# A change to a kernel

A Trainium2 kernel in raw Bass. Each change is traced through the code before it is run; then its result is given, and at the end why.

## The inputs

From the reference program:

~~~python
kernel_name = 'mk_cond_seq_d1_seqx_r2_7ccbf2'
~~~

The reference program's inputs, by name, type and shape:

~~~text
x: float32 [128, 128, 512]
cond_1024: float32 [128, 512]
mask_BxSxSx11_ik0: int32 [128, 128, 128, 11]
L0_cond_W_self: float32 [512, 1024]
L0_cond_b_self: float32 [512]
L0_cond_w_bias: float32 [11]
L0_cond_b_bias: float32 []
L0_cond_Wq: float32 [2, 512, 512]
L0_cond_bq: float32 [2, 512]
L0_cond_Wk: float32 [2, 512, 512]
L0_cond_bk: float32 [2, 512]
L0_cond_Wout: float32 [2, 16, 32, 512]
L0_cond_bout: float32 [2, 512]
~~~

## The kernel

This version passes the check below. Parts that the changes do not touch are left out, as marked.

~~~python
from contextlib import ExitStack
import concourse.bass as bass
from concourse import mybir
ALU = mybir.AluOpType
ACT = mybir.ActivationFunctionType
AX = mybir.AxisListType
F32 = mybir.dt.float32
F32R = mybir.dt.float32r
BF16 = mybir.dt.bfloat16
I32 = mybir.dt.int32
P = 128
Q = 32
NQ = P // Q
H = 16
DIRS = 2
KEYS = 20
NEG = -9000000000000000.0
MASKED = float(NEG)
def chunk_columns(ap, j):
    return ap.rearrange("k (p j) -> k p j", j=NQ)[:, :, j]
def due(count):
    return not (isinstance(count, int) and count <= 0)
# ... lines 23 to 34 left out
def load_half_rows(eng, v, n, par, sem):
    HB, MH = v["HB"], v["MH"]
# ... lines 37 to 43 left out
def build(nc, x, cond, adj, W_self, b_self, w_bias, b_bias, Wq, bq, Wk, bk, Wout, bout, out):
    B, N, F = x.shape
    NG = min(KEYS, N)
    L = adj.shape[3]
    C = F // P
    DH = F // H
    SCALE = 1.0 / float(DH) ** 0.5
    HC = P // DH
    KB = 32
    KBLOCKS = B // KB
    KT = KB * NG
    HB = KB // 2
    MH = NG // 2
    HALF = HB * NG
    WH = DIRS * NG
    NW = H * WH // P
    CB = 256
# ... lines 61 to 66 left out
    z_dram = nc.dram_tensor("z_dram", [2, 2, DIRS * C, NQ, B * NG], F32, kind="Internal").ap()
    c_dram = nc.dram_tensor("c_dram", [B, F], F32, kind="Internal").ap()
    with ExitStack() as whole:
        def scope(stack):
            def sb(name, shape, dt):
                return stack.enter_context(nc.sbuf_tensor(name, shape, dt))
            def sem(name):
                return stack.enter_context(nc.semaphore(name))
            return sb, sem
        sb, sem = scope(whole)
        low_banks = whole.enter_context(nc.psum_tensor("low_banks", [P, NQ, 512], F32))
        bank = [low_banks[:, i, :] for i in range(NQ)]
        bank += [whole.enter_context(nc.psum_tensor(f"bank{i}", [P, 512], F32))[:] for i in range(NQ, 8)]
# ... lines 80 to 88 left out
        v_stored = [sem(f"v_stored{i}") for i in range(4)]
        wkv_low, bk_done, bias_done = sem("wkv_low"), sem("bk_done"), sem("bias_done")
        ct_out, cq_out, stored = sem("ct_out"), sem("cq_out"), sem("c_stored")
# ... lines 92 to 98 stand in the diff
            nodes_t = sb("nodes_t", [P, C, KT], F32)
            nodes_h = sb("nodes_h", [P, C, KT], F32R)
            nodes_l = sb("nodes_l", [P, C, KT], F32R)
            wkv_h = sb("wkv_h", [P, 2 * DIRS, C, F], F32R)
# ... lines 103 to 108 stand in the diff
            ones = sb("ones", [P, P], F32R)
            with ExitStack() as first:
                prep = prepare_weights(nc, scope(first)[0], sem, bank, locals())
            with ExitStack() as second:
                keyed_stage = keys_and_values(nc, scope(second)[0], sem, bank, locals())
# ... lines 114 to 139 left out
def prepare_weights(nc, sb, sem, bank, v):
    B, F, C, CB, SCALE, HALF, MH = (v[n] for n in ("B", "F", "C", "CB", "SCALE", "HALF", "MH"))
# ... lines 142 to 144 left out
    R = F // P
# ... lines 146 to 203 left out
    WS_TURN = turns(C, lambda j: (ws_low, j + 1))
    WQ_TURN = turns(DIRS * C, lambda q: ((wq_even, wq_odd)[q % 2], q // 2 + 1))
    W2_TURN = turns(C, lambda j: ((w2_even, w2_odd)[j % 2], j // 2 + 1))
    COND_TURN, = turns(1, lambda i: (cond_out, 1))
    CT_TURN, = turns(1, lambda i: (ct_out, 1))
    CROW_TURN, = turns(1, lambda i: (crow_out, 1))
# ... lines 210 to 242 left out
        for par in range(2):
# ... lines 244 to 274 left out
        nc.vector.tensor_copy(v["ones"][:], w2t[:, 0, 0:P]).then_inc(ones_set, 1)
# ... lines 276 to 364 left out
    def tensor_program(pe):
# ... lines 366 to 368 left out
        def turn_rows(t, slot, j):
            turn_free(t)
            for r in range(R):
                mm = nc.tensor.transpose(turn_bank(t)[:, r * P:r * P + P], stage[:, slot, r, j * P:j * P + P],
# ... lines 373 to 382 left out
        def fold(n):
# ... lines 384 to 390 left out
            for j in range(C):
                mm = nc.tensor.matmul(bank[6 + n % 2][:], wqt[:, d, j, c * P:c * P + P], w1[j],
                                      start=(j == 0), stop=(j == C - 1))
            mm.then_inc(pe_fold, 1)
        def condition_query(pair):
# ... lines 396 to 400 left out
            for n in (2 * pair, 2 * pair + 1):
                d, c = n // C, n % C
                o = CB * (n % 2)
                for j in range(C):
                    mm = nc.tensor.matmul(pair_bank(pair)[:, o:o + B + 1],
# ... lines 406 to 409 left out
        for r in range(R):
            pe.wait_ge(w1_loaded[r], 16)
            for j in range(C):
                mm = nc.tensor.transpose(turn_bank(WS_TURN[j])[:, r * P:r * P + P],
# ... lines 414 to 426 left out
        for j in range(C):
            mm = nc.tensor.transpose(turn_bank(COND_TURN)[:, j * B:j * B + B], cond_rows[0:B, j * P:j * P + P],
# ... lines 429 to 435 left out
        for jo in range(C):
            for j in range(C):
                mm = nc.tensor.matmul(turn_bank(CT_TURN)[:, jo * B:jo * B + B], w2t[:, j, jo * P:jo * P + P],
# ... lines 439 to 443 left out
        for j in range(C):
            mm = nc.tensor.transpose(turn_bank(CROW_TURN)[0:B, j * P:j * P + P], cb[:, j, 0:B], identity[:])
# ... lines 446 to 458 left out
def keys_and_values(nc, sb, sem, bank, v):
    B, F, C, NG, KB, KBLOCKS, HB, MH, HALF, DH, SCALE = (v[n] for n in (
        "B", "F", "C", "NG", "KB", "KBLOCKS", "HB", "MH", "HALF", "DH", "SCALE"))
    ws_h, ws_l, wkv_h, wkv_l, cb, bk_s = (v[n] for n in ("ws_h", "ws_l", "wkv_h", "wkv_l", "cb", "bk_s"))
    HALVES = 2 * KBLOCKS
    NK = DIRS * C
    MQ = HALF // Q
    ZQ = Q // 2
    cq, bq_all, z_stored = v["cq"], v["bq_all"], v["z_stored"]
    assert MQ <= ZQ
    rows = v["rows"]
    xt, xh, xl = v["nodes_t"], v["nodes_h"], v["nodes_l"]
    ones = v["ones"]
# ... lines 472 to 476 left out
    fl = sb("kv_fl", [P, 2, C, HALF], F32R)
    kst = sb("kv_kst", [P, 2, HALF], F32)
    vst = sb("kv_vst", [P, 2, HB, Q], F32)
    vt = sb("kv_vt", [P, 4, HB, DH], F32)
    prod = sb("kv_prod", [P, 2, 2, HALF], F32)
    pt = sb("kv_pt", [P, 2 * MQ, Q], F32)
# ... lines 483 to 491 stand in the diff
    rc_done = sem("kv_rc_done")
    feat_out = sem("kv_feat_out")
# ... lines 494 to 498 left out
    k_stored, v_stored = v["k_stored"], v["v_stored"]
# ... lines 500 to 505 left out
    z_turned = sem("kv_z_turned")
    RING = 6
    SUM_SLOT = 2
    FEAT_SLOT = (4, 6, 8, 10)
    PROJ_SLOT = tuple(s for s in range(5 + 2 * NK) if s != SUM_SLOT and s not in FEAT_SLOT)
    SLOTS = len(PROJ_SLOT) + len(FEAT_SLOT) + 1
    assert (2 * SLOTS) % RING == 0 and len(PROJ_SLOT) == 2 * NK
    def slot_bank(par, slot):
        return bank[(SLOTS * par + slot) % RING][:, 0:HALF]
    def x_cols(ap, j, par):
        return ap[:, j, par * HALF:par * HALF + HALF]
    def halves(eng, body):
        def one_block(blk, last):
            first = isinstance(blk, int) and blk == 0
            body(blk, 2 * blk, 0, first, False, last)
# ... lines 521 to 526 stand in the diff
                load_half_rows(sp, v, n + 2, par, loaded[par])
            elif not last:
                sp.wait_ge(x_turned, C * HALVES)
# ... lines 530 to 554 stand in the diff
            if due(C * n):
                dve.wait_ge(rc_done, C * n)
            nc.vector.tensor_scalar(cbb[:].rearrange("p j (b h) -> p j b h", h=2),
                                    cb[:, :, bass.ds(n * HB, HB)].unsqueeze(3).to_broadcast([P, C, HB, 2]),
                                    1.0, None, ALU.mult).then_inc(cbb_ready, 1)
        def nonzero(n, par):
            dve.wait_ge(pe_sum, n + 1)
# ... lines 562 to 565 left out
        def features_out(n, par, j):
            dve.wait_ge(pe_feat, C * n + j + 1)
# ... lines 568 to 581 left out
        def constant_sums(n, p):
# ... lines 583 to 591 left out
            nc.vector.tensor_reduce(zs[:, p].rearrange("p k q -> p (k q)"), pt[:], AX.X, ALU.add).then_inc(z_summed, 1)
        def turn_constants(n):
            dve.wait_ge(z_low, n + 1)
            if due(n):
                dve.wait_ge(z_stored, 16 * 2 * NQ * n)
            nc.vector.transpose(zt[:], zz[:].bitcast(F32).rearrange("p h c k q -> p (h c k q)")
                                .rearrange("p (b i) -> p b i", i=Q)).then_inc(z_turned, 1)
        def one_half(blk, n, par, first, last, tail):
# ... lines 600 to 603 left out
            for j in range(C):
                constant_sums(n, 1 + j)
                if not last:
                    features_out(n + 1, 1 - par, j)
# ... lines 608 to 615 stand in the diff
                    dve.wait_ge(v_stored[m % 4], 64 * (2 * n + m // 4))
# ... lines 617 to 623 stand in the diff
                v["early_turn"](dve)
        nonzero(0, 0)
# ... lines 626 to 632 left out
    def gpsimd_program(pool):
        def conditions(n):
            pool.wait_ge(cbb_ready, n + 1)
            pool.wait_ge(nz_done, n + 1)
            for j in range(C):
                if due(C * (n - 1) + j + 1):
                    pool.wait_ge(feat_out, C * (n - 1) + j + 1)
                pool.tensor_tensor(rc[:, j, :].rearrange("p (m q) -> p m q", q=Q),
                                   nz[:].rearrange("p (m q) -> p m q", q=Q),
                                   cbb[:, j, :].unsqueeze(1).to_broadcast([P, MH, Q]),
                                   ALU.mult).then_inc(rc_done, 1)
# ... lines 644 to 647 left out
        def x_lows(n, par):
            for j in range(C):
# ... lines 650 to 655 stand in the diff
                pool.wait_ge(p_turned, NK * n + p - 1)
            pool.tensor_tensor(prod[:, p % 2, 1, :].rearrange("p (b m) -> p b m", m=NG),
                               kst[:, p % 2, :].rearrange("p (b m) -> p b m", m=NG),
                               cq[:, p, bass.ds(n * HB, HB)].unsqueeze(2).to_broadcast([P, HB, NG]),
                               ALU.mult).then_inc(by_condition, 1)
# ... lines 661 to 664 left out
        def one_half(blk, n, par, first, last, tail):
# ... lines 666 to 669 left out
            for j in range(C):
                by_conditions(n, 2 + j)
                if not last:
                    feature_low(n + 1, 1 - par, j)
# ... lines 674 to 684 stand in the diff
        def feature_high(n, par, j):
            act.wait_ge(feat_out, C * n + j + 1)
            if due(2 * NK * (n - 1)):
                act.wait_ge(pe_kv, 2 * NK * (n - 1))
            nc.scalar.activation(fh[:, par, j, :], fs[:, j % 2, :], ACT.Copy).then_inc(f_high, 1)
        def x_cast(n, par, j):
            act.wait_ge(x_turned, C * n + j + 1)
            act.wait_ge(pe_feat, C * (n - 1))
            nc.scalar.activation(x_cols(xh, j, par), x_cols(xt, j, par), ACT.Copy).then_inc(x_high, 1)
        def key_out(n, par, p):
            act.wait_ge(pe_kv, 2 * NK * n + p + 1)
            if due(16 * (4 * n + p // 2)):
                act.wait_ge(k_stored[p % 2], 16 * (4 * n + p // 2))
            if due(NK * n + p - 1):
                act.wait_ge(by_condition, NK * n + p - 1)
                act.wait_ge(by_bias, NK * n + p - 1)
# ... lines 701 to 716 left out
        def value_out(n, par, m):
# ... lines 718 to 724 left out
            else:
                nc.scalar.activation(vst[:, m % 2, :, 0:NG], src, ACT.Copy).then_inc(kv_out, 1)
        def one_half(blk, n, par, first, last, tail):
# ... lines 728 to 731 left out
            for j in range(C):
# ... lines 733 to 735 left out
                if not last:
                    feature_high(n + 1, 1 - par, j)
            for m in range(NK):
# ... lines 739 to 746 stand in the diff
        act.wait_ge(v["cq_out"], 2 * NK)
# ... lines 748 to 750 left out
    def tensor_program(pe):
        def free(n, par, slot, first, last):
# ... lines 753 to 765 left out
            if projected:
                pe.wait_ge(kv_out, 2 * NK * m + PROJ_SLOT.index(s) + 1)
# ... lines 768 to 771 left out
        def three(dst, wh, wl, mh, ml):
            for j in range(C):
                for k, (a, b) in enumerate(((wh, mh), (wh, ml), (wl, mh))):
# ... lines 775 to 787 stand in the diff
        def projection(n, par, p):
            m, c = p // C, p % C
            three(slot_bank(par, PROJ_SLOT[p]),
# ... lines 791 to 828 left out
def window_loop(nc, sb, sem, bank, low_banks, v):
    B, N, F, C, NG, L, DH, WH, NW = (v[n] for n in ("B", "N", "F", "C", "NG", "L", "DH", "WH", "NW"))
    ws_h, ws_l, a_rows, key_tile = (v[n] for n in ("ws_h", "ws_l", "a_rows", "key_tile"))
    identity, identity_b = v["identity"], v["identity_b"]
    PAIRS = B // 2
    AGES = 4
    WIN = 2 * AGES
    HU = H // 2
    UN = HU * NG
# ... lines 838 to 841 left out
    ZK = 4
    SLOTS = 4
    PARTS = ((0, 3), (3, 5))
    assert H * WH == NW * P and NW == 5 and AGES == 4 and N == P
    rows = sb("rows_main", [P, 2, 2 * N // Q, P], F32)
    xt = sb("xt_main", [P, C, WIN, N], F32)
    adj0 = sb("adj0", [P, EDGE * NG, L], I32)
    adj1 = sb("adj1", [EDGE * NG, N, L], I32)
    xs = sb("xs", [P, 2, F], F32)
    wb = sb("wb", [P, L], F32)
# ... lines 852 to 871 stand in the diff
    wtt = sb("wtt", [P, 2, NW, P], F32)
    vbd = sb("vbd", [P, 2, NW, SLOTS, 2 * DH], F32)
    xk = sb("xk", [P, 2, 2, F], F32)
    res = sb("res", [P, 2, 2, F], F32)
    rows_loaded = [sem("rows_loaded0"), sem("rows_loaded1")]
    key_loaded = [sem("key_loaded0"), sem("key_loaded1")]
    xs_loaded = sem("xs_loaded")
# ... lines 879 to 884 left out
    set_once = sem("set_once")
    cleared = sem("cleared")
    zc_cleared = sem("zc_cleared")
    x_turned = sem("x_turned")
    x_high = sem("x_high")
    x_low = sem("x_low")
    summed = sem("summed")
    nz_ready = sem("nz_ready")
# ... lines 893 to 895 left out
    pe_gen = sem("pe_gen")
    gen_taken = sem("gen_taken")
# ... lines 898 to 900 left out
    masked = sem("masked")
    m_done = [sem("m0_done"), sem("m1_done")]
# ... lines 903 to 905 left out
    s_added = sem("s_added")
# ... lines 907 to 918 left out
    out_taken = sem("out_taken")
    clipped = sem("clipped")
    res_ready = sem("res_ready")
    OUT, TURN = bank[6], bank[7]
# ... lines 923 to 928 stand in the diff
            self.n = 4 * k + c
            self.half = 2 * k + c // 2
            self.par = c % 2
            self.ring = 2 * (c % AGES)
        def back(self, a):
            return Pair(self.k, self.c - a)
        def real(self):
            return not isinstance(self.k, int) or 0 <= self.n < PAIRS
    def ages(t):
        return [a for a in range(AGES - 1, -1, -1) if t.back(a).real()]
    def scored(t, a):
        if isinstance(t.k, int):
            earlier = sum(len(ages(Pair(0, u))) for u in range(t.n))
            return earlier + len([o for o in ages(t) if o >= a])
        return 4 * t.n - 2 - a
    def has_window(t):
        return not isinstance(t.k, int) or 0 <= t.n < PAIRS + AGES - 1
# ... lines 946 to 956 stand in the diff
    def edge_group(t):
        return (t.n + 2) // 2 if isinstance(t.k, int) else 2 * t.k + (t.c + 2) // 2
    def has_edges(g):
        return not isinstance(g, int) or 0 <= g < EG
# ... lines 961 to 983 left out
    def load_keys(sp, t):
        d, hh = unit(t)
        o = C * d + 2 * hh
        lo, hi = window(t)
# ... lines 988 to 1004 left out
    def early_loads(sp):
# ... lines 1006 to 1009 left out
    def late_loads(sp):
        sp.dma_start(wb[:], v["w_bias"].partition_broadcast(P)).then_inc(edge_consts, 16)
        sp.dma_start(bb[:], v["b_bias"].partition_broadcast(P)).then_inc(edge_consts, 16)
# ... lines 1013 to 1016 left out
    def nonzero_rows(dve, p):
        dve.wait_ge(summed, 2 * p.n + 2)
        if p.back(4).real():
            dve.wait_ge(c_scaled, 2 * (p.n - 4) + 2)
            dve.wait_ge(pe_e, p.n - 3)
        nc.vector.tensor_scalar(nzf[:, p.ring:p.ring + 2], sums[:], 0.0, None, ALU.not_equal).then_inc(nz_ready, 1)
        spread = nzm[:, p.c % AGES, 0:2 * ZK].rearrange("p (b z) -> p b z", z=ZK)
        nc.vector.tensor_scalar(spread[:, :, 2:ZK], sums[:].unsqueeze(2).to_broadcast([P, 2, 2]), 0.0, None,
                                ALU.not_equal).then_inc(nz_ready, 1)
    def shape_of(d):
        return edges[d].shape[0], edges[d].shape[1]
# ... lines 1028 to 1033 stand in the diff
                                wb[0:R, :].unsqueeze(1).to_broadcast([R, X, L]), ALU.mult).then_inc(weighed, 1)
    def total_and_mask(dve, g, d):
# ... lines 1036 to 1042 stand in the diff
            if due(g):
                dve.wait_ge(mask_set, 2 * g)
            o = m0s[:].rearrange("p b m -> p (b m)")
        else:
# ... lines 1047 to 1061 stand in the diff
        sp.wait_ge(summed, 2)
        load_sum_rows(sp, Pair(0, 1))
    def load_constants(sp, p):
        for b in range(2):
            o = (2 * p.n + b) * NG
            sp.dma_start(zc[ZK * b:ZK * b + ZK, p.c % AGES, b, :].bitcast(F32).rearrange("k (h m) -> k h m", m=NG),
                         v["z_dram"][:, :, :, :, bass.ds(o, NG)].rearrange("e h p r m -> (e h) (p r) m")
# ... lines 1069 to 1079 stand in the diff
                         res[:, p.par, b, :]).then_inc(out_stored[p.par], 16)
        def slot(t):
            done, due4 = t.back(4), t.back(2)
            n = t.back(-2)
# ... lines 1084 to 1094 stand in the diff
                load_rows(sp, n)
            if t.c % 2 == 0:
                g = edge_group(t)
                if has_edges(g) and due(g):
# ... lines 1099 to 1108 left out
            if due4.real():
                if due(2 * (due4.n - 1)):
# ... lines 1111 to 1116 stand in the diff
                                 vv[lo:hi].rearrange("r b e -> r (b e)")).then_inc(vbd_loaded[due4.par], 16)
            if done.real():
                store(done, 1)
            if due4.real():
                if due(2 * (due4.n - 1)):
                    sp.wait_ge(res_ready, 2 * (due4.n - 1))
                sp.dma_start(xk[:, due4.par],
                             v["x"][bass.ds(2 * due4.n, 2)].rearrange("b n f -> n b f")).then_inc(xk_loaded[due4.par], 16)
            if n.real() and due(n.n - 1):
                sp.wait_ge(summed, 2 * n.n)
                load_sum_rows(sp, n)
            if due4.real():
                if due(2 * (due4.n - 1)):
                    sp.wait_ge(out_stored[due4.par], 32 * due4.half)
                sp.dma_start(res[:, due4.par].rearrange("p b f -> p (b f)"),
                             v["c_dram"][bass.ds(2 * due4.n, 2)].rearrange("(a b) f -> a (b f)", a=1)
                             .to_broadcast([P, 2 * F])).then_inc(c_loaded[due4.par], 16)
        slots(sp, slot, -1)
# ... lines 1135 to 1144 stand in the diff
            d, hh = unit(t)
            dve.wait_ge(pe_s, n)
            if a == 0:
                if p.back(4).real():
# ... lines 1149 to 1151 left out
            nc.vector.tensor_tensor(
# ... lines 1153 to 1155 left out
                ALU.add).then_inc(s_added, 1)
        def logits(p, b):
            return sc[:, p.ring + b, :].rearrange("p (h m) -> p h m", m=NG)
        def maxima(t, b):
            p = t.back(3)
            dve.wait_ge(s_added, scored(t, 3))
            nc.vector.tensor_reduce(mx[:, b, :], logits(p, b), AX.X, ALU.max).then_inc(mx_ready, 1)
        def denominators(p, b):
            n = 2 * p.n + b
            dve.wait_ge(e_ready, n + 1)
            nc.vector.tensor_reduce(sm[:, b, :], logits(p, b), AX.X, ALU.add).then_inc(sum_ready, 1)
            dve.wait_ge(sum_ready, n + 1)
            nc.vector.reciprocal(rs[:, b, :], sm[:, b, :]).then_inc(rs_ready, 1)
        def take_out(p, b):
# ... lines 1170 to 1176 stand in the diff
            if soft.real():
                add_masks(t, 3)
                maxima(t, 0)
                maxima(t, 1)
            if t.back(2).real():
# ... lines 1182 to 1188 left out
            if t.back(1).real():
                add_masks(t, 1)
            if nxt.real():
                if not (isinstance(nxt.k, int) and nxt.n == 0):
                    dve.wait_ge(rows_loaded[nxt.par], 16 * NQ * (nxt.half + 1))
# ... lines 1194 to 1210 stand in the diff
        return bank[4 + n][:, 0:2 * UN]
    def gpsimd_program(pool):
        pool.wait_ge(v["kv_out"], 4 * DIRS * C * v["KBLOCKS"])
        pool.memset(zc[:, 0].bitcast(F32), 0.0).then_inc(zc_cleared, 1)
        pool.memset(zc[:, 1:AGES].bitcast(F32), 0.0).then_inc(zc_cleared, 1)
        for s in v["k_stored"]:
            pool.wait_ge(s, 16 * DIRS * C * v["KBLOCKS"])
        for s in v["v_stored"]:
            pool.wait_ge(s, 32 * DIRS * C * v["KBLOCKS"])
        pool.memset(vbd[:], 0.0).then_inc(cleared, 1)
        def low(p, b):
            n = 2 * p.n + b
            pool.wait_ge(x_high, n + 1)
            pool.tensor_tensor(xl[:, :, b, :], xt[:, :, p.ring + b, :], xh[:, :, b, :].bitcast(F32),
                               ALU.subtract).then_inc(x_low, 1)
# ... lines 1226 to 1245 left out
        def slot(t):
            soft, late = t.back(3), t.back(4)
# ... lines 1248 to 1261 left out
    def scalar_program(act):
        def high(p, b):
            n = 2 * p.n + b
            if p.back(1).real():
                act.wait_ge(pe_self, n - 1)
                act.wait_ge(x_low, n - 1)
            nc.scalar.activation(xh[:, :, b, :], xt[:, :, p.ring + b, :], ACT.Copy).then_inc(x_high, 1)
        def scale_condition(p, b):
            if b == 0:
                act.wait_ge(c_loaded[p.par], 16 * (p.half + 1))
            nc.scalar.activation(res[:, p.par, b, :], res[:, p.par, b, :], ACT.Copy,
                                 scale=nzf[:, p.ring + b:p.ring + b + 1]).then_inc(c_scaled, 1)
# ... lines 1274 to 1283 stand in the diff
            nc.scalar.activation(s, s, ACT.Exp).then_inc(e_ready, 1)
        def weights_out(p, b, part):
            n = 2 * p.n + b
            if p.back(1).real():
                act.wait_ge(pe_out, n - 1)
            act.wait_ge((pe_ta, pe_tb)[part], n + 1)
# ... lines 1290 to 1301 stand in the diff
        def place_masks(t):
# ... lines 1303 to 1309 stand in the diff
            soft, late, nxt = t.back(3), t.back(4), t.back(-1)
            if late.real():
                clip(late, 0)
# ... lines 1313 to 1325 left out
            if late.real():
                clip(late, 1)
# ... lines 1328 to 1335 stand in the diff
                weights_out(soft, 0, 0)
                weights_out(soft, 0, 1)
            if t.c % 2 == 0 and t.real():
                place_masks(t)
            if has_window(nxt):
                keys_out(nxt, 2)
            if nxt.real():
                flags_out(nxt)
        slots(act, slot, -1)
# ... lines 1345 to 1362 stand in the diff
        def scores(t, a):
            p = t.back(a)
            n = scored(t, a)
            d, hh = unit(t)
            o = C * d + 2 * hh
# ... lines 1368 to 1374 stand in the diff
                pe.wait_ge(zc_loaded[p.par], 32 * (p.half + 1))
            if due(n - 2):
                pe.wait_ge(s_added, n - 2)
            nc.tensor.matmul(s_bank(t, a).rearrange("p (b x) -> p b x", b=2), flags[:, p.c % AGES, :], zu,
                             start=True, stop=False)
            for b in range(2):
                w = 2 * (AGES - 1 - a) + b
                dst = s_bank(t, a)[:, b * UN:b * UN + UN].rearrange("p (c r m) -> p c r m", c=2, r=NQ)
                for j in range(C):
                    mm = nc.tensor.matmul(dst, xt[:, j, p.ring + b, :],
                                          kx[:, t.par, :, 2 * j:2 * j + 2, w * NG:w * NG + NG]
                                          .rearrange("p r c m -> p c r m"), start=False, stop=(b == 1 and j == C - 1))
            mm.then_inc(pe_s, 1)
# ... lines 1388 to 1400 stand in the diff
            n = 2 * p.n + b
            pe.wait_ge(wt_ready, n + 1)
            if part == 1:
                pe.wait_ge(wtt_ready, 2 * n + 1)
            elif due(n):
                pe.wait_ge(wtt_ready, 2 * n)
            lo, hi = PARTS[part]
            for c in range(lo, hi):
                mm = nc.tensor.transpose(TURN[:, (c - lo) * P:(c - lo) * P + P], wt[:, b, c * P:c * P + P], identity[:])
            mm.then_inc((pe_ta, pe_tb)[part], 1)
        def values(p, b):
            n = 2 * p.n + b
# ... lines 1413 to 1430 stand in the diff
                pe.wait_ge(e_out, t.n + 1 if t.real() else PAIRS)
                turn_weights(late, 1, 0)
            if t.back(2).real():
                scores(t, 2)
            if late.real():
                turn_weights(late, 1, 1)
            if has_window(nxt):
                if t.c % 2 == 1 and t.back(1).real():
                    pe.wait_ge(mask_set, 2 * (t.back(1).half + 1))
# ... lines 1440 to 1444 left out
            if has_window(nxt):
                generate(nxt, 1)
            if soft.real():
                self_features(soft, 0, range(0, 2))
# ... lines 1449 to 1454 stand in the diff
                generate(nxt, 2)
            if nxt.real():
                if soft.real():
                    pe.wait_ge(wtt_ready, 2 * (2 * soft.n + 1))
                elif due(nxt.n):
                    pe.wait_ge(e_out, nxt.n)
# ... lines 1461 to 1473 stand in the diff
    import numpy as np
    import concourse.bacc as bacc
# ... lines 1476 to 1488 left out
~~~

## The check

Each version is built for the chip and then run in the instruction-level simulator with its race detector on. The run must end, and the outputs must be finite and agree with the reference within bounds. A version can fail by a data race, a semaphore race, a deadlock, NaN or inf, wrong values, a read of memory that it has not written, or a refusal by the build. The simulator fills memory that was never written with NaN and refuses most reads of bytes that still belong to an earlier tile.

## Change 1, to the kernel above

~~~diff
--- before.py
+++ after.py
@@ -92,7 +92,8 @@
         kv_out = sem("kv_out")
         z_stored = sem("z_stored")
         with ExitStack() as third:
-            windowed, early_loads, late_loads, first_loads, early_turn, early_mask = window_loop(nc, scope(third)[0], sem, bank, low_banks, locals())
+            (windowed, early_loads, late_loads, first_loads, first_constants, early_turn, early_weights, early_mask,
+             early_flags, early_sums, early_clear) = window_loop(nc, scope(third)[0], sem, bank, low_banks, locals())
         with ExitStack() as keyed:
             sb, _ = scope(keyed)
             rows = sb("rows", [P, NG, P], F32)
@@ -103,6 +104,7 @@
             wkv_l = sb("wkv_l", [P, 2 * DIRS, C, F], F32R)
             cb = sb("cb", [P, C, B + 1], F32)
             bk_s = sb("bk_s", [P, DIRS * C], F32)
+            chunk_sum = sb("chunk_sum", [P, HALF], F32)
             cq = sb("cq", [P, DIRS * C, B], F32)
             bq_all = sb("bq_all", [P, DIRS * C], F32)
             v_bias = sb("v_bias", [P, C], F32)
@@ -483,9 +485,11 @@
     zs = sb("kv_zs", [P, NK, 2, MQ], F32)
     zz = sb("kv_zz", [P, 2, NK, 2, ZQ], F32R)
     zt = sb("kv_zt", [P, NK * 4 * ZQ // Q, Q], F32)
+    chunk_sum = v["chunk_sum"]
     loaded, x_turned, x_high, x_low = v["kv_loaded"], v["kv_turned"], v["kv_high"], v["kv_low"]
     pads_set = sem("kv_pads_set")
     pe_sum = sem("kv_pe_sum")
+    chunks_added = sem("kv_chunks_added")
     nz_done = sem("kv_nz_done")
     cbb_ready = sem("kv_cbb_ready")
     pe_feat = sem("kv_pe_feat")
@@ -521,6 +525,13 @@
             body(blk, 2 * blk + 1, 1, False, last, last)
         blocks(eng, KBLOCKS, one_block)
     def sync_program(sp):
+        def store_constants(n):
+            sp.wait_ge(z_turned, n + 1)
+            for r in range(NQ):
+                for e in range(2):
+                    o = Q * r + ZQ * e
+                    sp.dma_start(v["z_dram"][e, :, :, r, bass.ds(n * HALF, HALF)]
+                                 .rearrange("h p (q i) -> q (h p) i", i=Q), zt[o:o + MQ]).then_inc(z_stored, 16)
         def one_half(blk, n, par, first, last, tail):
             if not tail:
                 sp.wait_ge(x_turned, C * (n + 1))
@@ -530,25 +541,23 @@
                 for s in k_stored:
                     sp.wait_ge(s, 16 * C)
                 v["early_loads"](sp)
-            if last:
                 sp.wait_ge(pe_feat, C * HALVES)
                 sp.wait_ge(f_low, C * HALVES)
                 v["late_loads"](sp)
             for m in range(NK):
                 d, c = m // C, m % C
+                if last and m == NK - 1:
+                    v["first_constants"](sp)
                 sp.wait_ge(v_turned, NK * n + m + 1)
                 for k in range(NQ):
                     sp.dma_start(v["v_dram"][NQ * c + k, d, :, bass.ds(n * HB, HB), :],
                                  vt[Q * k:Q * k + NG, m % 4]).then_inc(v_stored[m % 4], 16)
+                if last and m == 3:
+                    store_constants(n)
             if last:
                 v["first_loads"](sp)
-            sp.wait_ge(z_turned, n + 1)
-            for r in range(NQ):
-                for e in range(2):
-                    o = Q * r + ZQ * e
-                    sp.dma_start(v["z_dram"][e, :, :, r, bass.ds(n * HALF, HALF)]
-                               .rearrange("h p (q i) -> q (h p) i", i=Q),
-                                 zt[o:o + MQ]).then_inc(z_stored, 16)
+            else:
+                store_constants(n)
         halves(sp, one_half)
     def vector_program(dve):
         def pick_condition(n):
@@ -608,8 +617,6 @@
             constant_sums(n, 5)
             if not tail:
                 turn_x(blk + 1, n + 2, par)
-            if last:
-                v["early_mask"](dve)
             for m in range(NK):
                 dve.wait_ge(kv_out, 2 * NK * n + NK + m + 1)
                 if due(64 * (2 * n + m // 4)):
@@ -617,7 +624,16 @@
                 nc.vector.transpose(vt[:, m % 4], vst[:, m % 2]).then_inc(v_turned, 1)
                 if m < 2:
                     constant_sums(n, 6 + m)
-            turn_constants(n)
+                if last and m == 3:
+                    turn_constants(n)
+                if last and m == 4:
+                    v["early_weights"](dve)
+                if last and m == 5:
+                    v["early_mask"](dve)
+            if last:
+                v["early_flags"](dve)
+            else:
+                turn_constants(n)
             if tail and not last:
                 dve.wait_ge(pe_feat, C * HALVES)
                 dve.wait_ge(x_low, C * HALVES)
@@ -650,6 +666,15 @@
                 pool.wait_ge(x_high, C * n + j + 1)
                 pool.tensor_tensor(x_cols(xl, j, par), x_cols(xt, j, par), x_cols(xh, j, par).bitcast(F32),
                                    ALU.subtract).then_inc(x_low, 1)
+        def add_chunks(n, par):
+            pool.wait_ge(x_turned, C * n + C)
+            if due(n):
+                pool.wait_ge(pe_sum, n)
+            for j in range(1, C):
+                if j > 1:
+                    pool.wait_ge(chunks_added, (C - 1) * n + j - 1)
+                pool.tensor_tensor(chunk_sum[:], x_cols(xt, 0, par) if j == 1 else chunk_sum[:], x_cols(xt, j, par),
+                                   ALU.add).then_inc(chunks_added, 1)
         def by_conditions(n, p):
             pool.wait_ge(kv_out, 2 * NK * n + p + 1)
             if due(NK * n + p - 1):
@@ -674,11 +699,17 @@
             by_conditions(n, 6)
             by_conditions(n, 7)
             if not tail:
+                add_chunks(n + 2, par)
                 x_lows(n + 2, par)
+            elif not last:
+                pool.wait_ge(pe_feat, C * HALVES)
+                v["early_clear"](pool)
             constants_low(n)
+        add_chunks(0, 0)
         conditions(0)
         for j in range(C):
             feature_low(0, 0, j)
+        add_chunks(1, 1)
         pool.wait_ge(v["cq_out"], 2 * NK)
         halves(pool, one_half)
     def scalar_program(act):
@@ -739,8 +770,10 @@
                 value_out(n, par, m)
                 if m < C and not tail:
                     x_cast(n + 2, par, m)
-                if m == 5:
+                if m == (2 if last else 5):
                     constants_high(n)
+            if tail and not last:
+                v["early_sums"](act)
         for j in range(C):
             feature_high(0, 0, j)
         act.wait_ge(v["bk_done"], 1)
@@ -775,13 +808,12 @@
                     mm = nc.tensor.matmul(dst, a(j), b(j), start=(j == 0 and k == 0), stop=(j == C - 1 and k == 2))
             return mm
         def sums(n, par):
-            pe.wait_ge(x_low, C * n + C)
-            for j in range(C):
-                for k, part in enumerate((xh, xl)):
-                    mm = nc.tensor.matmul(slot_bank(1 - par, SUM_SLOT), ones[:], x_cols(part, j, par),
-                                          start=(j == 0 and k == 0), stop=(j == C - 1 and k == 1))
-            mm.then_inc(pe_sum, 1)
+            pe.wait_ge(chunks_added, (C - 1) * (n + 1))
+            nc.tensor.matmul(slot_bank(1 - par, SUM_SLOT), ones[:].bitcast(F32), chunk_sum[:],
+                             start=True, stop=True).then_inc(pe_sum, 1)
         def features(n, par, jo):
+            if jo == 0:
+                pe.wait_ge(x_low, C * n + C)
             three(slot_bank(1 - par, FEAT_SLOT[jo]),
                   lambda j: ws_h[:, j, jo * P:jo * P + P], lambda j: ws_l[:, j, jo * P:jo * P + P],
                   lambda j: x_cols(xh, j, par), lambda j: x_cols(xl, j, par)).then_inc(pe_feat, 1)
@@ -852,20 +884,19 @@
     bb = sb("bb", [P, 1], F32)
     vb = sb("vb", [P, N], F32)
     cn = sb("cn", [P, N], F32)
-    mk = sb("mk", [P, N], F32)
     m0s = sb("m0s", [P, EDGE, NG], F32)
     m1r = sb("m1r", [EDGE * NG, N], F32)
+    nzm = sb("nzm", [P, AGES, P], BF16)
+    sums = sb("sums", [P, 2], F32)
+    nzf = sb("nzf", [P, WIN], F32)
     xh = sb("xh_main", [P, C, 2, N], F32R)
     xl = sb("xl_main", [P, C, 2, N], F32R)
     flags = sb("flags", [P, AGES, N], F32R)
-    nzm = sb("nzm", [P, AGES, P], BF16)
     masks = sb("masks", [P, DIRS, WIN, NG], F32)
     kx = sb("kx", [P, 2, NQ, 2 * C, WIN * NG], F32)
     zc = sb("zc", [P, AGES, 2, DIRS * HM], F32R)
     sc = sb("sc", [P, WIN, DIRS * HM], F32)
     wt = sb("wt", [P, 2, NW * P], F32)
-    sums = sb("sums", [P, 2], F32)
-    nzf = sb("nzf", [P, WIN], F32)
     mx = sb("mx", [P, 2, DIRS * H], F32)
     sm = sb("sm", [P, 2, DIRS * H], F32)
     rs = sb("rs", [P, 2, DIRS * H], F32)
@@ -923,6 +954,10 @@
     MASK = low_banks[:, 0, 2 * UN:2 * UN + EDGE * NG]
     ROUNDS = ((0, 1, 2), (3, 4, 5), (6, 7))
     NR = len(ROUNDS)
+    def closing(p):
+        return isinstance(p.k, int) and p.n == PAIRS - 1
+    def out_bank(p, b):
+        return bank[5 - AGES * PAIRS % 2] if closing(p) and b == 0 else OUT
     class Pair:
         def __init__(self, k, c):
             self.k, self.c = k, c
@@ -946,11 +981,29 @@
     def window(t):
         ws = [2 * (AGES - 1 - a) for a in ages(t)]
         return min(ws), max(ws) + 2
-    def generated(g, lo, hi):
-        n = len(ROUNDS[g])
-        return low_banks[:, :, 0:n * UN].rearrange("p r (u x) -> p r u x", u=n)[:, :, :, lo * NG:hi * NG]
-    def taken(t, g, lo, hi):
-        return kx[:, t.par, :, ROUNDS[g][0]:ROUNDS[g][-1] + 1, lo * NG:hi * NG]
+    def rounds(t):
+        if isinstance(t.k, int):
+            lo, hi = window(t)
+            if hi - lo == 2:
+                return (tuple(range(2 * C)),)
+            if hi - lo < WIN:
+                return (tuple(range(C)), tuple(range(C, 2 * C)))
+        return ROUNDS
+    def gone(t):
+        if isinstance(t.k, int):
+            return sum(len(rounds(Pair(u // 4, u % 4))) for u in range(min(t.n, PAIRS + AGES - 1)))
+        return NR * t.n - 4
+    def round_at(t, place):
+        n = len(rounds(t))
+        return {1: (0, None, None), 2: (0, None, 1), 3: (0, 1, 2)}[n][place]
+    def generated(t, g):
+        lo, hi = window(t)
+        n, w = len(rounds(t)[g]), (hi - lo) * NG
+        return low_banks[:, :, 0:n * w].rearrange("p r (u x) -> p r u x", u=n)
+    def taken(t, g):
+        lo, hi = window(t)
+        r = rounds(t)[g]
+        return kx[:, t.par, :, r[0]:r[-1] + 1, lo * NG:hi * NG]
     def unit(t):
         u = t.c % 4
         return u // 2, u % 2
@@ -1028,6 +1081,10 @@
     def count_and_weigh(dve, g, d):
         R, X = shape_of(d)
         dve.wait_ge(adj_loaded[d], (16, 16 * EDGE)[d] * (g + 1))
+        if d == 1:
+            dve.wait_ge(m_done[0], g + 1)
+        elif due(g):
+            dve.wait_ge(m_done[1], g)
         nc.vector.tensor_reduce(cn[0:R, 0:X], edges[d][:], AX.X, ALU.add).then_inc(edge_sum, 1)
         dve.wait_ge(edge_sum, 2 * g + d + 1)
         nc.vector.tensor_tensor(edges[d][:].bitcast(F32), edges[d][:],
@@ -1036,7 +1093,7 @@
         R, X = shape_of(d)
         dve.wait_ge(weighed, 2 * g + d + 1)
         nc.vector.tensor_reduce(vb[0:R, 0:X], edges[d][:].bitcast(F32), AX.X, ALU.add).then_inc(bias_sum[d], 1)
-        nc.vector.tensor_scalar(mk[0:R, 0:X], cn[0:R, 0:X], 0.0, MASKED, ALU.is_le, ALU.mult).then_inc(masked, 1)
+        nc.vector.tensor_scalar(cn[0:R, 0:X], cn[0:R, 0:X], 0.0, MASKED, ALU.is_le, ALU.mult).then_inc(masked, 1)
         dve.wait_ge(bias_sum[d], g + 1)
         dve.wait_ge(masked, 2 * g + d + 1)
         if d == 0:
@@ -1047,15 +1104,38 @@
             if due(g):
                 dve.wait_ge(pe_m1, g)
             o = m1r[:]
-        nc.vector.scalar_tensor_tensor(out=o, in0=vb[0:R, 0:X], scalar=bb[0:R, :], in1=mk[0:R, 0:X],
+        nc.vector.scalar_tensor_tensor(out=o, in0=vb[0:R, 0:X], scalar=bb[0:R, :], in1=cn[0:R, 0:X],
                                        op0=ALU.add, op1=ALU.add).then_inc(m_done[d], 1)
     def early_turn(dve):
         dve.wait_ge(rows_loaded[0], 16 * NQ)
         turn_pair(dve, Pair(0, 0), range(C))
-    def early_mask(dve):
+    def early_weights(dve):
         dve.wait_ge(edge_consts, 32)
         count_and_weigh(dve, 0, 0)
+    def early_mask(dve):
         total_and_mask(dve, 0, 0)
+    def early_flags(dve):
+        dve.wait_ge(set_once, 3)
+        nonzero_rows(dve, Pair(0, 0))
+        count_and_weigh(dve, 0, 1)
+        total_and_mask(dve, 0, 1)
+    def row_sums(act, p):
+        act.wait_ge(xs_loaded, 16 * p.n + 16)
+        if p.back(1).real():
+            act.wait_ge(nz_ready, 2 * p.n)
+        for b in range(2):
+            nc.scalar.activation(xs[:, b, :], xs[:, b, :], ACT.Copy, accum_out=sums[:, b:b + 1]).then_inc(summed, 1)
+    def early_sums(act):
+        row_sums(act, Pair(0, 0))
+    def early_clear(pool):
+        pool.memset(nzm[:], 0.0).then_inc(set_once, 1)
+        pool.wait_ge(set_once, 1)
+        for b in range(2):
+            pool.memset(nzm[:, :, ZK * b:ZK * b + 2], 1.0).then_inc(set_once, 1)
+    def first_constants(sp):
+        sp.wait_ge(v["z_stored"], 16 * 2 * NQ * 2 * v["KBLOCKS"])
+        sp.wait_ge(zc_cleared, 1)
+        load_constants(sp, Pair(0, 0))
     def first_loads(sp):
         sp.wait_ge(bias_sum[0], 1)
         load_edges(sp, 1, 0)
@@ -1069,11 +1149,8 @@
                          ).then_inc(zc_loaded[p.par], 16)
     def sync_program(sp):
         sp.wait_ge(v["stored"], 16)
-        sp.wait_ge(v["z_stored"], 16 * 2 * NQ * 2 * v["KBLOCKS"])
         for s in v["k_stored"]:
             sp.wait_ge(s, 16 * DIRS * C * v["KBLOCKS"])
-        for s in v["v_stored"]:
-            sp.wait_ge(s, 32 * DIRS * C * v["KBLOCKS"])
         def store(p, b):
             sp.wait_ge(res_ready, 2 * p.n + b + 1)
             sp.dma_start(v["out"][bass.ds(2 * p.n + b, 1)].rearrange("b n f -> (b n) f"),
@@ -1084,11 +1161,12 @@
             if t.real():
                 if t.back(4).real():
                     sp.wait_ge(pe_s, scored(t.back(1), 3))
-                elif t.n < 2:
-                    sp.wait_ge(zc_cleared, t.n + 1)
-                load_constants(sp, t)
+                elif t.n == 1:
+                    sp.wait_ge(zc_cleared, 2)
+                if not (isinstance(t.k, int) and t.n == 0):
+                    load_constants(sp, t)
             if has_window(n) and due(t.n + 1):
-                sp.wait_ge(pe_gen, NR * (t.n + 1))
+                sp.wait_ge(pe_gen, gone(t.back(-1)))
                 load_keys(sp, n)
             if n.real() and due(t.n + 1):
                 sp.wait_ge(x_turned, C * (t.n + 1))
@@ -1111,6 +1189,8 @@
                     sp.wait_ge(pe_out, 2 * (due4.n - 1))
                 else:
                     sp.wait_ge(cleared, 1)
+                    for s in v["v_stored"]:
+                        sp.wait_ge(s, 32 * DIRS * C * v["KBLOCKS"])
                 vv = v["v_dram"].rearrange("h d m b e -> (h d m) b e")[:, bass.ds(2 * due4.n, 2), :]
                 for c, s, lo, hi in value_pieces():
                     sp.dma_start(vbd[lo - P * c:hi - P * c, due4.par, c, s, :],
@@ -1135,10 +1215,6 @@
         for s in out_stored:
             sp.wait_ge(s, 32 * (PAIRS // 2))
     def vector_program(dve):
-        nc.vector.memset(nzm[:], 0.0).then_inc(set_once, 1)
-        dve.wait_ge(set_once, 1)
-        for b in range(2):
-            nc.vector.memset(nzm[:, :, ZK * b:ZK * b + 2], 1.0).then_inc(set_once, 1)
         def add_masks(t, a):
             p = t.back(a)
             n = scored(t, a)
@@ -1170,7 +1246,7 @@
             n = 2 * p.n + b
             dve.wait_ge(c_scaled, n + 1)
             dve.wait_ge(pe_out, n + 1)
-            nc.vector.tensor_tensor(res[:, p.par, b, :], OUT[:], res[:, p.par, b, :], ALU.add).then_inc(out_taken, 1)
+            nc.vector.tensor_tensor(res[:, p.par, b, :], out_bank(p, b), res[:, p.par, b, :], ALU.add).then_inc(out_taken, 1)
         def slot(t):
             soft, late = t.back(3), t.back(4)
             nxt = t.back(-1)
@@ -1194,17 +1270,16 @@
                     if soft.real():
                         dve.wait_ge(x_low, 2 * soft.n + 2)
                     turn_pair(dve, nxt, range(C))
-                nonzero_rows(dve, nxt)
+                    nonzero_rows(dve, nxt)
             g = edge_group(t if t.c % 2 == 0 else t.back(1))
-            if has_edges(g) and (due(g) or t.c % 2):
+            if has_edges(g) and due(g):
                 count_and_weigh(dve, g, t.c % 2)
             if soft.real():
                 take_out(soft, 0)
             if t.real():
                 add_masks(t, 0)
-            if has_edges(g) and (due(g) or t.c % 2):
+            if has_edges(g) and due(g):
                 total_and_mask(dve, g, t.c % 2)
-        dve.wait_ge(set_once, 3)
         slots(dve, slot, -1)
     def s_bank(t, a):
         n = scored(t, a) % 2 if isinstance(t.k, int) else a % 2
@@ -1274,10 +1349,12 @@
         def clip(p, b):
             act.wait_ge(out_taken, 2 * p.n + b + 1)
             nc.scalar.activation(res[:, p.par, b, :], res[:, p.par, b, :], ACT.Relu).then_inc(clipped, 1)
-        def keys_out(t, j):
-            act.wait_ge(pe_gen, NR * t.n + 1 + j)
-            lo, hi = window(t)
-            nc.scalar.activation(taken(t, j, lo, hi), generated(j, lo, hi), ACT.Copy).then_inc(gen_taken, 1)
+        def keys_out(t, place):
+            g = round_at(t, place)
+            if g is None:
+                return
+            act.wait_ge(pe_gen, gone(t) + 1 + g)
+            nc.scalar.activation(taken(t, g), generated(t, g), ACT.Copy).then_inc(gen_taken, 1)
         def exponentials(p, b):
             act.wait_ge(s_shifted, 2 * p.n + b + 1)
             s = sc[:, p.ring + b, :]
@@ -1290,12 +1367,6 @@
             lo, hi = PARTS[part]
             nc.scalar.activation(wtt[:, b, lo:hi, :].rearrange("p c t -> p (c t)"), TURN[:, 0:(hi - lo) * P],
                                  ACT.Copy).then_inc(wtt_ready, 1)
-        def row_sums(p):
-            act.wait_ge(xs_loaded, 16 * p.n + 16)
-            if p.back(1).real():
-                act.wait_ge(nz_ready, 2 * p.n)
-            for b in range(2):
-                nc.scalar.activation(xs[:, b, :], xs[:, b, :], ACT.Copy, accum_out=sums[:, b:b + 1]).then_inc(summed, 1)
         def flags_out(p):
             act.wait_ge(pe_e, p.n + 1)
             nc.scalar.activation(flags[:, p.c % AGES, :], TURN[:, 0:N], ACT.Copy).then_inc(e_out, 1)
@@ -1303,7 +1374,7 @@
             if t.back(3).real():
                 act.wait_ge(s_added, scored(t, 3))
             act.wait_ge(m_done[0], t.half + 1)
-            act.wait_ge(pe_gen, NR * (t.n + 1) + NR)
+            act.wait_ge(pe_gen, gone(t.back(-2)))
             for d, m in enumerate((m0s[:], MASK.rearrange("p (b m) -> p b m", b=EDGE))):
                 nc.scalar.activation(masks[:, d, t.ring:t.ring + EDGE, :], m, ACT.Copy).then_inc(mask_set, 1)
         def slot(t):
@@ -1328,8 +1399,8 @@
             if soft.real():
                 scale_condition(soft, 0)
                 scale_condition(soft, 1)
-            if nxt.real():
-                row_sums(nxt)
+            if nxt.real() and not (isinstance(nxt.k, int) and nxt.n == 0):
+                row_sums(act, nxt)
             if has_window(nxt):
                 keys_out(nxt, 1)
             if soft.real():
@@ -1345,18 +1416,22 @@
     def tensor_program(pe):
         pe.wait_ge(v["cq_out"], 2 * DIRS * C)
         pe.wait_ge(v["kv_out"], 4 * DIRS * C * v["KBLOCKS"])
-        def generate(t, g):
+        def generate(t, place):
             d, hh = unit(t)
             lo, hi = window(t)
+            w = (hi - lo) * NG
+            g = round_at(t, place)
+            if g is None:
+                return
             if g == 0:
                 pe.wait_ge(key_loaded[t.par], 16 * (t.half + 1))
-            if due(NR * t.n + g):
-                pe.wait_ge(gen_taken, NR * t.n + g)
-            for i, u in enumerate(ROUNDS[g]):
+            if due(gone(t) + g):
+                pe.wait_ge(gen_taken, gone(t) + g)
+            for i, u in enumerate(rounds(t)[g]):
                 j, c = u // 2, u % 2
                 for r in range(NQ):
                     s = slice(Q * r, Q * r + Q)
-                    mm = nc.tensor.matmul(low_banks[:, r, i * UN + lo * NG:i * UN + hi * NG],
+                    mm = nc.tensor.matmul(low_banks[:, r, i * w:i * w + w],
                                           a_rows[s, C * d + 2 * hh + c, j, :],
                                           key_tile[s, t.par, c, lo * NG:hi * NG], start=True, stop=True)
             mm.then_inc(pe_gen, 1)
@@ -1368,7 +1443,7 @@
             zu = zc[:, p.c % AGES, :, o * NQ * NG:(o + 2) * NQ * NG]
             opening = a == ages(t)[0]
             if opening:
-                pe.wait_ge(gen_taken, NR * t.n + NR)
+                pe.wait_ge(gen_taken, gone(t.back(-1)))
             if a == 0:
                 pe.wait_ge(x_turned, C * (p.n + 1))
                 pe.wait_ge(e_out, p.n + 1)
@@ -1388,13 +1463,18 @@
         def self_features(p, b, chunks):
             n = 2 * p.n + b
             if chunks[0] == 0:
-                if due(n):
+                if closing(p):
+                    if b == 0:
+                        pe.wait_ge(s_added, 4 * PAIRS - 1)
+                    else:
+                        pe.wait_ge(out_taken, n - 1)
+                elif due(n):
                     pe.wait_ge(out_taken, n)
                 pe.wait_ge(x_low, n + 1)
             for j in chunks:
                 h, l = xh[:, j, b, :], xl[:, j, b, :]
                 for k, (a, m) in enumerate(((h, ws_h), (h, ws_l), (l, ws_h))):
-                    mm = nc.tensor.matmul(OUT[:], a, m[:, j, :], start=(j == 0 and k == 0), stop=False)
+                    mm = nc.tensor.matmul(out_bank(p, b), a, m[:, j, :], start=(j == 0 and k == 0), stop=False)
             if chunks[-1] == C - 1:
                 mm.then_inc(pe_self, 1)
         def turn_weights(p, b, part):
@@ -1413,18 +1493,32 @@
             pe.wait_ge(vbd_loaded[p.par], 16 * PIECES * (p.half + 1))
             pe.wait_ge(wtt_ready, 2 * n + 2)
             for c in range(NW):
-                mm = nc.tensor.matmul(OUT[:, 3 * c * DH:(3 * c + SLOTS) * DH], wtt[:, b, c, :],
+                mm = nc.tensor.matmul(out_bank(p, b)[:, 3 * c * DH:(3 * c + SLOTS) * DH], wtt[:, b, c, :],
                                       vbd[:, p.par, c, :, b * DH:b * DH + DH], start=False, stop=(c == NW - 1))
             mm.then_inc(pe_out, 1)
         def flag_rows(p):
             pe.wait_ge(nz_ready, 2 * p.n + 2)
             nc.tensor.matmul(TURN[:, 0:N], nzm[:, p.c % AGES, :], identity_b[:], start=True, stop=True).then_inc(pe_e, 1)
         def turn_mask(t):
-            pe.wait_ge(gen_taken, NR * (t.n + 1) + NR - 1)
+            pe.wait_ge(gen_taken, gone(t.back(-2)) - 1)
             pe.wait_ge(m_done[1], t.half + 1)
             nc.tensor.transpose(MASK, m1r[:], identity[0:EDGE * NG, 0:EDGE * NG]).then_inc(pe_m1, 1)
+        def last_scored(t):
+            soft, late = t.back(3), t.back(4)
+            scores(t, 3)
+            self_features(soft, 0, range(0, C))
+            turn_weights(late, 1, 0)
+            turn_weights(late, 1, 1)
+            values(late, 1)
+            self_features(soft, 1, range(0, C))
+            turn_weights(soft, 0, 0)
+            turn_weights(soft, 0, 1)
+            values(soft, 0)
         def slot(t):
             soft, late, nxt = t.back(3), t.back(4), t.back(-1)
+            if soft.n == PAIRS - 1:
+                last_scored(t)
+                return
             if soft.real():
                 scores(t, 3)
             if late.real():
@@ -1449,6 +1543,8 @@
                 turn_weights(soft, 0, 0)
                 self_features(soft, 0, range(2, C))
                 turn_weights(soft, 0, 1)
+            if t.n == 0:
+                scores(t, 0)
             if t.c % 2 == 0 and t.real():
                 turn_mask(t)
             if has_window(nxt):
@@ -1461,13 +1557,14 @@
                 flag_rows(nxt)
             if soft.real():
                 values(soft, 0)
-            if t.real():
+            if t.real() and t.n > 0:
                 scores(t, 0)
             if soft.real():
                 self_features(soft, 1, range(0, C))
         all_slots(slot, -1)
     return ((sync_program, vector_program, gpsimd_program, scalar_program, tensor_program),
-            early_loads, late_loads, first_loads, early_turn, early_mask)
+            early_loads, late_loads, first_loads, first_constants, early_turn, early_weights, early_mask, early_flags,
+            early_sums, early_clear)
 _INS = ["x", "cond_1024", "mask_BxSxSx11_ik0", "L0_cond_W_self", "L0_cond_b_self", "L0_cond_w_bias",
         "L0_cond_b_bias", "L0_cond_Wq", "L0_cond_bq", "L0_cond_Wk", "L0_cond_bk", "L0_cond_Wout", "L0_cond_bout"]
 def kernel(**inputs):
~~~

### Trace

1. Hunks in order.
 - `window_loop` returns more callables. `chunk_sum` [P, HALF] and `chunks_added` are new.
 - sync: `store_constants`; late loads move one half earlier; `first_constants`.
 - vector: in the last half `turn_constants` goes to m=3, `early_weights` to m=4, `early_mask` to m=5, and `early_flags` after the loop.
 - gpsimd: `add_chunks`, `early_clear`. scalar: `constants_high` at m=2 in the last half, `early_sums`.
 - tensor: `sums` becomes one fp32 matmul; the x_low wait goes to `features`.
 - window: `mk` is removed, nzm/sums/nzf move up; `rounds`/`gone` replace NR counts; `out_bank`, `last_scored`, early `scores(0,0)`; the v_stored wait moves to the vbd load.

2. Sizes. NW=5 gives H*WH=640 and KEYS=20. With DH=32, as the 32-row transposes suit, F=512, C=4, HALF=320. EDGE=4 fits the mask columns, L=11 from the input name.

3. `chunk_sum`: for n=0, j=1..3 gives chunks_added 1,2,3; `sums(0)` waits 3. For n=1 the pool waits pe_sum 1, so the single buffer is free; j=2 waits 3+1=4, j=3 waits 5; `sums(1)` waits 6. Could the pool stall the tensor queue? In half n the pool waits pe_sum n+2, met by `sums(n+1)`, whose chunks were added a half earlier. In the printed pool code no cycle appears. GpSimd may add from SBUF; `ones[:].bitcast(F32)` with fp32 `chunk_sum` gives matching operand types.

4. Is xt rewritten under `add_chunks`? `turn_x` for n+2 follows `constant_sums(n,5)`, which needs pool products issued after `add_chunks(1,1)`. At the end, `early_turn` waits pe_feat C*HALVES, and the last features follow the last `sums`, which waited for the chunks. Closed.

5. Overlay: the third scope closes before the keyed one opens, so window buffers share bytes with keyed ones. Window bytes, padded to 32: rows_main 8192, xt_main 24576, adj0 28096, adj1 33728, xs 37824, wb/bb 37920, vb 38432, cn 38944, m0s 39264, m1r 39776, nzm 40800, sums 40832, nzf 40864. Keyed: rows 10240, nodes_t 20480, nodes_h 30720, nodes_l 40960. All early buffers end below 40960, so they cover rows and nodes only. Who last reads nodes_l? `features`, counted in pe_feat. `early_clear` waits `pe_feat, C * HALVES`; late loads wait it too; `early_sums` waits xs_loaded, behind that wait if the unprinted late load issues it. The bytes are free.

6. Moving late loads to half HALVES-2: does the queue then wait on its own v stores? features(n+1) run beside key projections; vector takes them before the value transposes. f_low comes from the pool's loop. No cycle.

7. Last half: `constants_high` at m=2 needs all eight z sums. Vector's `constant_sums(n,7)` follows transpose m=1, needing value_out(1) only. z_low follows, then `turn_constants` at m=3, then the store after v store m=3. At m=7, `first_constants` waits zc_cleared 1, and the pool's memset waits all kv_out, including value_out(7). That needs transpose m=5, which needs v store m=1. Issued. No cycle. z_stored is 128*HALVES, all halves.

8. `zc` memset target: after xh, xl, flags, masks (52384) and kx (93344), zc spans 93344 to 113824: wkv_l, cb, bk_s, chunk_sum, cq and possibly the first kv buffers. Projections and sums are finished once kv_out is complete; cq is read by earlier pool work, which the same kv_out wait covers, since the last value_out needs transpose m=5 and vector waits for all by_condition counts before that transpose. Nothing printed still reads there.

9. The sync program no longer waits v_stored before constants, and `scores(0,0)` can now release `add_masks` into sc while v stores m=4..7 read vt. Do these overlap? sc is 113824 to 134304. Keyed data end near 108400+48B; before vt come fl 10240, kst 2560, vst 4096 and the unprinted buffers (fs, nz, rc, cbb, fh by their uses, about 19.1 KiB in decimal). For B=128 vt lies near 150528 to 158720, in vbd and xk. vbd is cleared by the pool after its kept v_stored waits; the xk load follows the new v_stored wait on sync. On that estimate, disjoint from sc.

10. Set-up of nzm: set_once goes 1, then 2, 3 on the pool; vector waits 3 before writing the spread columns, and tensor reads after nz_ready. `nonzero_rows` for pair 0 is now only in `early_flags`, so nz_ready stays two per pair.

11. cn in place: count(g,1) waits m_done[0] g+1, count(g,0) waits m_done[1] g. The final reader of cn increments m_done. Closed. For g=0 both directions are early, and the slot now demands `due(g)`.

12. Rounds: windows 0,1,2 have 2,4,6 columns groups, rounds 1,2,2, widths 8*40=320, 4*80=320, 4*120=480. gone(3)=5=3*3-4; gone(4)=8. MASK is columns 320:400 of bank 0. For t=0, turn_mask waits gone(2)-1=2, then window 1's last round writes 0:320. Window 2's 480 columns hit MASK, but slot 1 waits mask_set 2 first. Tail window PAIRS also follows an odd slot with that wait. `place_masks` waits gone(t+2), so tensor is not writing bank 0 then.

13. `scores(0,0)` early: it waits gen_taken 1, x_turned 4, zc_loaded 32, e_out 1, none dependent on later tensor work in slot 0. The comparisons on `t.n` sit under `all_slots`, whose body is unprinted.

14. `last_scored`: score 4*PAIRS is even, so bank 4; the closing half uses bank 5, whose last score is 4*PAIRS-1, and it waits exactly s_added 4*PAIRS-1. b=1 uses bank 6 after out_taken 2*PAIRS-2, both of late's. pe_out and pe_self orders keep b=0 then b=1. take_out reads the same `out_bank`.

15. Can the new order deadlock? self_features(soft,0) now precedes turn_weights(late,1,0) and needs x_low, hence scalar's `high(soft,0)`. That deadlocks if scalar takes late's weights before `high`; those slot lines are left out, so this stays open.

16. No certain fault appears. The riskiest new access is zc and sc before the v stores finish; the byte layout and the zc_cleared and z_stored waits close it. The remaining risk is the last slot's order. The forecast is a pass.

Verdict before the run: it passes the check (chance of passing: 70 in 100).

### Result

The version passed the check. It also gave the right result on a Trainium2 chip.

## Why change 1 passed

A near version failed with a data race:

~~~text
RaceCondition: Single-core race (core 0)
WRITE(sums) without proper synchronization with prior op READ(kv_fl) which is PE instruction #1978, but this WRITE is only synchronized with PE instructions through #1952.
Prior Instruction I-8034 :  PE Matmult out=[dt.float32@low_banks_set:[[2048, 128], [1, 320]]] in=[dt.float32r@kv_fl_set+1280:[[2560, 128], [1, 320]], dt.float32r@wkv_h_set+256:[[8192, 128], [1, 128]]] start_tensor_calc=False stop_tensor_calc=False tile_size=(128, 128) tile_position=(0, 0) 
[cut]
~~~

From that version to this one:

~~~diff
--- before.py
+++ after.py
@@ -888,4 +888,6 @@
     m1r = sb("m1r", [EDGE * NG, N], F32)
     nzm = sb("nzm", [P, AGES, P], BF16)
+    sums = sb("sums", [P, 2], F32)
+    nzf = sb("nzf", [P, WIN], F32)
     xh = sb("xh_main", [P, C, 2, N], F32R)
     xl = sb("xl_main", [P, C, 2, N], F32R)
@@ -896,6 +898,4 @@
     sc = sb("sc", [P, WIN, DIRS * HM], F32)
     wt = sb("wt", [P, 2, NW * P], F32)
-    sums = sb("sums", [P, 2], F32)
-    nzf = sb("nzf", [P, WIN], F32)
     mx = sb("mx", [P, 2, DIRS * H], F32)
     sm = sb("sm", [P, 2, DIRS * H], F32)
@@ -1082,4 +1082,8 @@
         R, X = shape_of(d)
         dve.wait_ge(adj_loaded[d], (16, 16 * EDGE)[d] * (g + 1))
+        if d == 1:
+            dve.wait_ge(m_done[0], g + 1)
+        elif due(g):
+            dve.wait_ge(m_done[1], g)
         nc.vector.tensor_reduce(cn[0:R, 0:X], edges[d][:], AX.X, ALU.add).then_inc(edge_sum, 1)
         dve.wait_ge(edge_sum, 2 * g + d + 1)
~~~

The easiest place to break was the early write of `sums`. `early_sums` runs on the scalar engine one half before the keyed stage ends, and window buffers share bytes with keyed ones.

In the passing version `sums` and `nzf` are declared right after `nzm`. They occupy bytes 40800 to 40864, inside `nodes_l`, which ends at 40960. Its last readers are the `features` matmuls. `sp.wait_ge(pe_feat, C * HALVES)` stands before `late_loads`, and `row_sums` waits `xs_loaded`. That load's issue is not printed; the clean run supports that it follows the wait. `nzf` is written by vector after its own `pe_feat` wait.

In the near version `sums` stood after `wt`, far higher. The message names that WRITE against a PE matmul reading `kv_fl` with `wkv_h`. The write was ordered only through PE instruction #1952, the reader is #1978. Counted in elements, the offsets 1280 and 256 put the reader in a half with `par` 1, in its third key projection (`c` 2, `j` 0), which `pe_feat` does not cover. At 12 matmuls a projection, its second matmul is the 26th after #1952. So #1952 fits the end of the half before, whose `value_out` calls stand ahead of `early_sums` on the scalar engine, and not a `features` matmul, since `FEAT_SLOT` ends at slot 10 and projections fill the slots after it. Moving the declaration removes that overlap.

The deciding rule, from the message and code, is that an early write must be ordered, here by a wait, after the last reader of its bytes. The near diff also adds `m_done` waits guarding `cn`; the printed message does not test those.

The trace in hindsight. Step 5 decided it: it adds the window buffers up to 40864, below 40960, and ties the bytes to `pe_feat`. Its link through `xs_loaded` rested on a left-out load and was stated as conditional. Step 11 rightly closes the reuse of `cn` by the `m_done` waits.

Step 16 ranked zc and sc as riskiest; the near run shows that the placement of `sums` was the sharper risk, already closed in step 5. Step 9's estimate of vt used unprinted buffers.

The pass settles for this run the open order in step 15, the unprinted `all_slots` in step 13 and the overlap in step 9.

To carry over. When a write is moved earlier into a phase whose scratch memory overlays it, add up the buffer's byte offset, find the last reader of those bytes, and check that the write's wait covers that reader and not just an earlier stage on the same engine.
